# A change to a kernel

A Trainium2 kernel in Tile. Each change is traced through the code before it is run; then its result is given, and at the end why.

## The inputs

From the reference program:

~~~python
kernel_name = 'mk_conv_seq_d1_conv_nchw512_3e84c6'
def setup_inputs(seed: int = 0):
    np.random.seed(seed)
    _w = jnp.asarray
    def _rec_inputs():
        import jax
        import jax.numpy as jnp
        _gk = jax.random.key(seed)
        x = -0.0001732 + 1 * jax.random.normal(jax.random.fold_in(_gk, 1), (4, 512, 48, 48), jnp.float32)
        return x
    x = _rec_inputs()
    def _L0_conv_setup():
        import math
        import jax, jax.numpy as jnp
        import numpy as np
        EPS = 1e-05
        NUM_GROUPS = 32
        def _group_norm(x, scale, bias):
            b, c, h, w = x.shape
            xr = x.reshape(b, NUM_GROUPS, c // NUM_GROUPS, h, w)
            mean = xr.mean(axis=(2, 3, 4), keepdims=True)
            var = xr.var(axis=(2, 3, 4), keepdims=True)
            xn = ((xr - mean) * jax.lax.rsqrt(var + EPS)).reshape(b, c, h, w)
            return xn * scale[None, :, None, None] + bias[None, :, None, None]
        key = jax.random.key(seed)
        ks = jax.random.split(key, 4)
        B, C, H, W = (4, 512, 48, 48)
        return {'x': jax.random.normal(ks[0], (B, C, H, W), dtype=jnp.float32), 'gn_scale': jnp.ones((C,), dtype=jnp.float32), 'gn_bias': jnp.zeros((C,), dtype=jnp.float32), 'qkv_w': jax.random.normal(ks[1], (3 * C, C), dtype=jnp.float32) * (1.0 / math.sqrt(C)), 'qkv_b': jnp.zeros((3 * C,), dtype=jnp.float32), 'proj_w': jax.random.normal(ks[2], (C, C), dtype=jnp.float32) * (1.0 / math.sqrt(C)), 'proj_b': jnp.zeros((C,), dtype=jnp.float32), 'num_heads': 8}
    _L0_conv_all = _L0_conv_setup()
    _L0_conv_in = {k: v for k, v in _L0_conv_all.items() if k in ('gn_scale', 'gn_bias', 'qkv_w', 'qkv_b', 'proj_w', 'proj_b', )}
    del _L0_conv_all
    return {
        "x": x,
        "L0_conv_gn_scale": _L0_conv_in["gn_scale"],
        "L0_conv_gn_bias": _L0_conv_in["gn_bias"],
        "L0_conv_qkv_w": _L0_conv_in["qkv_w"],
        "L0_conv_qkv_b": _L0_conv_in["qkv_b"],
        "L0_conv_proj_w": _L0_conv_in["proj_w"],
        "L0_conv_proj_b": _L0_conv_in["proj_b"],
    }
~~~

## The kernel

This version passes the check below. Parts that the changes do not touch are left out, as marked.

~~~python
import math
from collections import deque
from contextlib import ExitStack
import numpy as np
import concourse.bass as bass
import concourse.tile as tile
from concourse import mybir
from concourse._compat import with_exitstack
from concourse.masks import make_identity
F32 = mybir.dt.float32
F32R = mybir.dt.float32r
F16 = mybir.dt.float16
# ... lines 13 to 18 left out
B, C, T = 4, 512, 48 * 48
HEADS, D = 8, 64
GROUP = C // 32
EPS = 1e-5
P = 128
NC = C // P
NPAIR = HEADS // 2
NG = B * NPAIR
NT = T // P
SCALE = float(np.float16(1.0 / math.sqrt(math.sqrt(D))))
BURST = 3
BEHIND = 2
# ... lines 31 to 34 left out
QB = 512
QBLOCKS = [(o, min(QB, T - o)) for o in range(0, T, QB)]
NQ = len(QBLOCKS)
# ... lines 38 to 50 left out
):
    nc = tc.nc
    const = ctx.enter_context(tc.tile_pool(name="const", bufs=1))
# ... lines 54 to 57 left out
    work = ctx.enter_context(tc.tile_pool(name="work", bufs=2))
    ps_s = ctx.enter_context(tc.tile_pool(name="ps_s", bufs=2, space=PSUM))
# ... lines 60 to 62 left out
    def load_x(b):
        chunks = []
        for c in range(NC):
# ... lines 66 to 69 left out
            chunks.append(t)
# ... lines 71 to 92 left out
    for sign, base in ((1, 0), (-1, GROUP - 1)):
        nc.gpsimd.affine_select(
# ... lines 95 to 97 left out
            fill=0.0,
# ... lines 99 to 106 left out
    nc.vector.tensor_scalar(bqk, bqkv[:, : 2 * NC], SCALE, None, ALU.mult)
    kq = []
    for s in range(2):
# ... lines 110 to 119 left out
        kq.append((ke, ko, qe, qo, vv))
    sums = []
    for s in range(2):
        t = const.tile([P, GTB], F32, name=f"sums{s}")
        nc.vector.memset(t, 1.0)
        sums.append(t)
    gab = {}
    def norm_items(b):
# ... lines 128 to 134 left out
        def finish():
# ... lines 136 to 142 left out
            nc.vector.tensor_tensor(dev2, dev, dev, ALU.mult)
            var = work.tile([P, NC], F32, tag="gvar", name=f"var_{b}")
            nc.vector.tensor_tensor(var, mv[:, :, 1], dev2, ALU.add)
# ... lines 146 to 148 left out
            nc.vector.tensor_scalar(veps, pv, EPS, None, ALU.add)
# ... lines 150 to 152 left out
            nc.vector.tensor_tensor(ga, rstd, gsc, ALU.mult)
            mga = work.tile([P, NC], F32, tag="mga", name=f"mga_{b}")
            nc.vector.tensor_tensor(mga, mean, ga, ALU.mult)
# ... lines 156 to 158 left out
        for c in range(NC):
            items.append((1.5, lambda c=c: chunk(c)))
        items.append((0.5, finish))
        return items
    def pair_items(g):
        b, pr = divmod(g, NPAIR)
# ... lines 165 to 167 left out
        def load_hn(key, j):
            t = blkp.tile([P, NC, GTB], F32, tag="blk", name=f"hn_{g}_{key}")
            ga, gb = gab[b]
            for c in range(NC):
                nc.gpsimd.tensor_scalar(
# ... lines 173 to 176 left out
                    ALU.mult,
                    ALU.add,
# ... lines 179 to 191 left out
        def project(part, key, name, done):
            for c in range(NC):
                def one(c=c):
                    mm(part, key, c, name)
                    if c == NC - 1:
                        done(pw[name])
                items.append((0.64, one))
        def put_qk(part, j, even, odd):
            def done(ps):
                col = part * NPAIR + pr
                for lo, t in ((0, even), (D, odd)):
                    nc.scalar.activation(
                        t[lo : lo + D, bass.ts(j, GTB)],
                        ps[lo : lo + D, :],
                        AF.Identity,
                        bias=bqk[lo : lo + D, col : col + 1],
                        scale=SCALE,
                    )
            return done
        def put_v(j):
            def done(ps):
                vt = work.tile([P, GTB], F16, tag="vt", name=f"vt_{g}_{j}")
                col = 2 * NPAIR + pr
                nc.scalar.activation(vt, ps, AF.Identity, bias=bqkv[:, col : col + 1])
                pt = ps_w.tile([P, GTPB, 2, D], F16, tag="pw", name=f"vtr_{g}_{j}")
                for i in range(GTPB):
                    nc.tensor.transpose(
                        pt[:, i, :, :].rearrange("p h d -> p (h d)"),
                        vt[:, bass.ts(i, P)],
                        ident,
                    )
                nc.vector.tensor_copy(vv[:, bass.ts(j, GTPB), :, 0:D], pt)
            return done
        def max_tile(j, i, s, mx):
            t0 = (j * GTPB + i) * P
            for h, (q, k) in enumerate(((qe, ke), (qo, ko))):
# ... lines 228 to 237 left out
        def put_max(j, mx):
# ... lines 239 to 244 left out
            for h, (lo, q) in enumerate(((D, qe), (0, qo))):
# ... lines 246 to 254 left out
        for j in range(GNB):
            items.append((0.0, lambda j=j: load_hn(("k", j), j)))
            project(1, ("k", j), f"k{j}", put_qk(1, j, ke, ko))
        for j in range(GNB):
            items.append((0.0, lambda j=j: load_hn(("qv", j), j)))
            project(0, ("qv", j), f"q{j}", put_qk(0, j, qe, qo))
            project(2, ("qv", j), f"v{j}", put_v(j))
# ... lines 262 to 264 left out
            items.append((0.0, new_mx))
            for i in range(GTPB):
                for s in range(GNB):
                    items.append(
                        (0.35, lambda j=j, i=i, s=s, mx=mx: max_tile(j, i, s, mx[0]))
                    )
            items.append((0.3, lambda j=j, mx=mx: put_max(j, mx[0])))
            items.append(("block", j))
        return items
    atts = {}
    def proj_items(b, j):
        cols = bass.ts(j, GTB)
        at, pw = {}, {}
        def load():
            at[0] = blkp.tile([P, NC, GTB], F32, tag="blk", name=f"a32_{b}_{j}")
            for c in range(NC):
                nc.gpsimd.tensor_copy(at[0][:, c, :], atts[b * NPAIR + c][:, cols])
        def one(o, c):
# ... lines 283 to 291 left out
            if c == NC - 1:
                xt = xs[b][o][:, cols]
                nc.vector.scalar_tensor_tensor(
                    xt, pw[o], bproj[:, o : o + 1], xt, ALU.add, ALU.add
# ... lines 296 to 298 left out
        for o in range(NC):
            for c in range(NC):
                items.append((0.64, lambda o=o, c=c: one(o, c)))
        return items
    def attend(g, items):
# ... lines 304 to 308 left out
        total = sum(w for w, _ in items) or 1.0
        done, nxt = 0.0, 0
# ... lines 311 to 314 left out
            ps = ps_s.tile([P, 2, 512], F32, tag="ps", name=f"ps_{g}_{k}")
# ... lines 316 to 325 left out
        def values(k):
# ... lines 327 to 350 left out
            for jj in (j - 1, j):
# ... lines 352 to 355 left out
                nc.gpsimd.tensor_tensor(
                    att[:, bass.ts(jj, GTB)], avs[jj], ib, ALU.mult
                )
        n = len(steps)
        for k in range(n + LAG):
# ... lines 361 to 363 left out
            while nxt < len(items) and done <= share:
                w, run = items[nxt]
                run()
                done += w
# ... lines 368 to 370 left out
        while nxt < len(items):
            items[nxt][1]()
            nxt += 1
    def merged(items, at_block):
        found = []
        for it in items:
            if it[0] == "block":
                found += at_block(it[1])
            else:
                found.append(it)
        return found
    nothing = lambda j: []
    for _, run in norm_items(0) + merged(pair_items(0), nothing):
        run()
    last = B * NPAIR - 1
    for g in range(last + 1):
        b, pr = divmod(g, NPAIR)
# ... lines 388 to 399 left out
        for _, run in proj_items(B - 1, j):
# ... lines 401 to 414 left out
):
    nc = tc.nc
    RES = NC
    const = ctx.enter_context(tc.tile_pool(name="const", bufs=1))
    xpool = ctx.enter_context(tc.tile_pool(name="xpool", bufs=1))
    qkp = ctx.enter_context(tc.tile_pool(name="qkp", bufs=3))
    vpool = ctx.enter_context(tc.tile_pool(name="vpool", bufs=1))
    apool = ctx.enter_context(tc.tile_pool(name="apool", bufs=1))
    ppool = ctx.enter_context(tc.tile_pool(name="ppool", bufs=3))
    work = ctx.enter_context(tc.tile_pool(name="work", bufs=2))
    small = ctx.enter_context(tc.tile_pool(name="small", bufs=2))
    dram = ctx.enter_context(tc.tile_pool(name="dram", bufs=4, space=DRAM))
    ps_s = ctx.enter_context(tc.tile_pool(name="ps_s", bufs=3, space=PSUM))
# ... lines 428 to 430 left out
    SPARE = {(1, 2): lambda c: ("res", RES), (1, 3): lambda c: (f"a32_{c}", 1)}
    def load_x(b, j, c, engine):
        o, n = QBLOCKS[j]
        name = f"x_{b}_{c}_{j}"
        if (b, j) in SPARE:
            tag, bufs = SPARE[b, j](c)
# ... lines 437 to 458 left out
    for c in range(NC):
        for j in range(NQ):
# ... lines 461 to 478 left out
        wproj[c] = work.tile([P, C], F32, tag="res", bufs=RES, name=f"wproj_{c}")
# ... lines 480 to 494 left out
    bq = const.tile([P, NC], F32, name="bq")
    bkq = const.tile([P, NC], F32, name="bkq")
    nc.gpsimd.tensor_scalar(bq, bqkv[:, :NC], SCALE, None, ALU.mult)
    nc.gpsimd.tensor_scalar(bkq, bqkv[:, NC : 2 * NC], SCALE, None, ALU.mult)
    nc.gpsimd.tensor_tensor(bkq, bkq, bq, ALU.subtract)
# ... lines 500 to 502 left out
            return ps_s.tile([P, 2, QB], F32, tag="ps", name=name)[:, 0, :]
# ... lines 504 to 508 left out
    ALL = range(NC)
# ... lines 510 to 513 left out
    def stats(b, j, c):
        if b not in stat:
            stat[b] = small.tile([P, NC, NQ, 6], F32, tag="st", bufs=1, name=f"st_{b}")
        nc.vector.bn_stats(stat[b][:, c, j, :], hn[b, c, j])
    def aggregate(b, chunks=ALL):
# ... lines 519 to 524 left out
    def group_scale(b, chunks=ALL):
# ... lines 526 to 533 left out
        nc.vector.tensor_scalar(veps, grouped[:, :, 1], EPS, None, ALU.add)
        rstd = small_tile(NGROUP, "rstd")
        nc.gpsimd.tensor_tensor(rstd, veps, mhalf, ALU.pow)
        both = small_tile(SQ * 2, "both").rearrange("p (s c) -> p s c", s=2)
        spread = both.rearrange("p s (g j) -> p s g j", g=NGROUP)
        nc.vector.tensor_copy(
            spread[:, 0], grouped[:, :, 0:1].to_broadcast((P, NGROUP, GROUP))
        )
        coef[b, chunks[0]] = both, spread, rstd
    def coefficients(b, chunks=ALL):
        both, spread, rstd = coef.pop((b, chunks[0]))
        nc.vector.tensor_copy(
            spread[:, 1], rstd.unsqueeze(2).to_broadcast((P, NGROUP, GROUP))
        )
        cols = small_tile(SQ * 2, "cols").rearrange("p (s c) -> p s c", s=2)
        nc.vector.transpose(cols, both)
        cs = slice(chunks[0], chunks[-1] + 1)
        ga, mga, gb = (
            small.tile([P, NC], F32, tag=f"{n}{chunks[0] % 2}", name=f"{n}_{b}")[:, cs]
            for n in ("ga", "mga", "gb")
        )
        nc.vector.tensor_tensor(ga, cols[:, 1, cs], gsc[:, cs], ALU.mult)
        nc.vector.tensor_tensor(mga, cols[:, 0, cs], ga, ALU.mult)
        nc.vector.tensor_tensor(gb, gbi[:, cs], mga, ALU.subtract)
        for i, c in enumerate(chunks):
            ab[b, c] = ga[:, i : i + 1], gb[:, i : i + 1]
    def norm(b, j, c):
        t = hn[b, c, j]
        ga, gb = ab[b, c]
        nc.vector.tensor_scalar(t, t, ga, gb, ALU.mult, ALU.add)
    def norm_chunk(b, c):
        ga, gb = ab[b, c]
        for j in range(NQ):
            t = hn[b, c, j]
            nc.scalar.activation(t, t, AF.Identity, bias=gb, scale=ga)
    def piece(us, run, first=False, last=False, when=None):
        return [us, run, first, last, when, 0, NG]
    def chain_pieces(us, one, steps):
        def run(chunks):
            for c in chunks:
                one(c)
        return [
            piece(us * len(chunks), lambda chunks=chunks: run(chunks), i == 0, last)
            for i, chunks in enumerate(steps)
            for last in (i == len(steps) - 1,)
        ]
    HALVES = (range(NC // 2), range(NC // 2, NC))
    WHOLE = (range(NC),)
    qk, normed = {}, {}
    def qk_steps(g, part, j, bank=None):
        b, pr = divmod(g, NPAIR)
        o, n = QBLOCKS[j]
        pw = {0: bank}
        def one(c):
            if g not in qk:
                qk[g] = [
                    qkp.tile([P, T], F16, tag=a, name=f"{a}_{g}") for a in ("q", "k")
                ]
            if c == 0 and bank is None:
                pw[0] = chain_bank(f"pqk_{g}_{part}_{j}")
            w0 = part * C + pr * P
            for lo in (0, D):
                nc.tensor.matmul(
                    pw[0][lo : lo + D, :n],
                    wqkv[:, c, w0 + lo : w0 + lo + D],
                    hn[b, c, j],
                    start=(c == 0),
                    stop=(c == NC - 1),
                )
            def evacuate():
                col = part * NPAIR + pr
                nc.vector.tensor_scalar(
                    qk[g][part][:, o : o + n],
                    pw[0][:, :n],
                    bqkv[:, col : col + 1],
                    SCALE,
                    ALU.add,
                    ALU.mult,
                )
            if bank is not None:
                return evacuate
            if c == NC - 1:
                evacuate()
        return one
    def qk_chain(g, part, j):
        n = QBLOCKS[j][1]
        steps = qk_steps(g, part, j)
        return chain_pieces(n / 600.0, steps, HALVES if n == QB else WHOLE)
    HALF = QB // 2
    wino = []
    parts, weights, sent = {}, {}, {}
    pool_work = deque()
    def x_of(g, j, upper, second):
        b = g // NPAIR
        return [
            hn[b, 2 * upper + c, j][:, second * HALF : (second + 1) * HALF]
            for c in range(2)
        ]
    def w_of(g, part, upper):
        w0 = part * C + g % NPAIR * P
        return wqkv[:, 2 * upper : 2 * upper + 2, w0 : w0 + P]
    def weight_sums(g):
        a11, a12, a21, a22 = (w_of(g, part, up) for part in (0, 1) for up in (0, 1))
        s = [
            work.tile([P, 2, P], F32, tag=f"s{i}", bufs=1, name=f"s{i}_{g}")
            for i in range(4)
        ]
        nc.gpsimd.tensor_tensor(s[0], a21, a22, ALU.add)
        nc.gpsimd.tensor_tensor(s[2], a11, a21, ALU.subtract)
        nc.gpsimd.tensor_tensor(s[1], s[0], a11, ALU.subtract)
        nc.gpsimd.tensor_tensor(s[3], a12, s[1], ALU.subtract)
        weights[g] = s
    def x_sums(k, which):
        g, j = wino[k]
        b11, b12, b21, b22 = (x_of(g, j, up, sec) for up in (0, 1) for sec in (0, 1))
        if which == 4:
            t = parts[k, 2]
            ins = b21, [t[:, 0], t[:, 1]]
        else:
            t = work.tile([P, 2, HALF], F32, tag=f"t{which}", name=f"t{which}_{g}_{j}")
            if which == 1:
                ins = b12, b11
            elif which == 3:
                ins = b22, b12
            else:
                ins = b22, [parts[k, 1][:, 0], parts[k, 1][:, 1]]
        for c in range(2):
            nc.gpsimd.tensor_tensor(t[:, c], ins[0][c], ins[1][c], ALU.subtract)
        parts[k, which] = t
    def free(k, which):
        if which == 0:
            return k == 0 or (k - 1, 3) in sent
        return k < 2 or (k - 2, {1: 3, 2: 4, 3: 2}[which]) in sent
    def there(k):
        g, j = wino[k]
        b = g // NPAIR
        return b == 0 or all((b, j, c) in normed for c in ALL)
    def prepare(upto, count):
        while pool_work and count > 0:
            k, which = pool_work[0]
            if k > upto or not there(k) or not free(k, which):
                return
            pool_work.popleft()
            if which == 0:
                weight_sums(wino[k][0])
            else:
                x_sums(k, which)
            count -= 1
    def ready_for(k, which):
        while pool_work and pool_work[0] <= (k, 9) and (k, which) not in parts:
            assert there(pool_work[0][0]) and free(*pool_work[0])
            prepare(k, 1)
    def temp(n, tag, name):
        return work.tile([P, n], F32, tag=tag, bufs=1, name=name)
    def product(to, w, xs):
        for c in range(2):
            for lo in (0, D):
                nc.tensor.matmul(
                    to[lo : lo + D, :],
                    w[:, c, lo : lo + D],
                    xs[c],
                    start=(c == 0),
                    stop=(c == 1),
                )
    def halves_of(t):
        return [t[:, 0], t[:, 1]]
    def wino_pieces(g, js):
        b, pr = divmod(g, NPAIR)
        first = len(wino)
        for j in js:
            k = len(wino)
            if not wino or wino[-1][0] != g:
                pool_work.append((k, 0))
            wino.append((g, j))
            pool_work.extend((k, which) for which in (1, 3, 2))
        col = slice(pr, pr + 1)
        u3 = {}
        def two_banks(name):
            bank = chain_bank(name)
            return bank[:, :HALF], bank[:, HALF:]
        def scaled(engine, to, ps, other):
            engine.scalar_tensor_tensor(to, ps, SCALE, other, ALU.mult, ALU.add)
        def one(i, j):
            if g not in qk:
                qk[g] = [
                    qkp.tile([P, T], F16, tag=a, name=f"{a}_{g}") for a in ("q", "k")
                ]
            p1, p2 = two_banks(f"p12_{g}_{j}")
            product(p1, w_of(g, 0, 0), x_of(g, j, 0, 0))
# ... lines 723 to 729 stand in the diff
            ready_for(k, 2)
            p6, p7 = two_banks(f"p67_{g}_{j}")
            product(p6, weights[g][1], halves_of(parts[k, 2]))
            product(p7, weights[g][2], halves_of(parts[k, 3]))
            sent[k, 2] = True
            x_sums(k, 4)
            u2 = parts[k, "u2"] = temp(HALF, "u2q", f"u2q_{g}_{j}")
            scaled(nc.vector, u2, p6, parts[k, "t1"])
# ... lines 738 to 760 stand in the diff
                product(p4, w_of(g, 1, 1), halves_of(parts[first + i, 4]))
                sent[first + i, 4] = True
            o = QBLOCKS[js[0]][0]
            to = qk[g][1][:, o : o + 2 * QB].rearrange("p (a t) -> p a t", a=2)
            scaled(
                nc.vector,
                to[:, :, :HALF],
                last_bank[0].rearrange("p (a t) -> p a t", a=2),
                u3[0].rearrange("p (a t) -> p a t", a=2),
            )
        us = QB / 300.0
        found = []
        for i, j in enumerate(js):
            for run in (one, two, three):
                p = piece(us, lambda run=run, i=i, j=j: run(i, j), True, True)
                found.append(p + [first + i])
        found.append(piece(us, four, True, True) + [first + 1])
        return found
    def small_pieces(g, j):
        n = QBLOCKS[j][1]
        bank, evacuate = {}, []
        def one_part(part):
            if part == 0:
                bank[0] = chain_bank(f"pqk_{g}_{j}")
            one = qk_steps(g, part, j, bank[0][:, part * n : (part + 1) * n])
            for c in ALL:
                done = one(c)
            evacuate.append(done)
            if part == 1:
                for done in evacuate:
                    done()
        us = n / 150.0
        return [
            piece(us, lambda: one_part(0), True, False),
            piece(us, lambda: one_part(1), False, True),
        ]
    GROUPS = ((0, 1), (2, 3), (4,))
    def group_pieces(g, js):
        return wino_pieces(g, js) if len(js) == 2 else small_pieces(g, *js)
    vv = {}
    def v_chain(b, half, i):
        cols = bass.ts(half, C // 2)
        pw = {}
        def one(a):
            if a == 0:
                if i == 0:
                    vv[b, half] = vpool.tile(
                        [P, NT, C // 2], F16, tag=f"v{half}", name=f"v{half}_{b}"
                    )
                pw[0] = chain_bank(f"pv_{b}_{half}_{i}").rearrange(
                    "p (a n) -> p a n", a=2
                )
            at = (i + a) * P % QB
            for c in range(NC):
                for lo in (0, D):
                    nc.tensor.matmul(
                        pw[0][lo : lo + D, a, :],
                        hn[b, c, i * P // QB][:, at + lo : at + lo + D],
                        wqkv[:, c, 2 * C + half * C // 2 :][:, : C // 2],
                        start=(c == 0),
                        stop=(c == NC - 1),
                    )
            if a == 1:
                nc.vector.tensor_tensor(
                    vv[b, half][:, i : i + 2, :],
                    pw[0],
                    bv[:, cols].unsqueeze(1).to_broadcast((P, 2, C // 2)),
                    ALU.add,
                )
        return chain_pieces(1.72, one, (range(1), range(1, 2)))
    now = [0]
    tasks, loads = deque(), deque()
    atts, res, at32 = {}, {}, {}
    atd, fetched, fetch_at = {}, {}, {}
    fetches, order = [], deque()
    proj_list = [
        (j, range(m, m + QB // n))
        for j, (_, n) in enumerate(QBLOCKS)
        for m in range(0, NC, QB // n)
    ]
    def rows_of(dram_tensor, b, j, chunks):
        o, n = QBLOCKS[j]
        found = dram_tensor[b, chunks[0] * P : (chunks[-1] + 1) * P, o : o + n]
        return found.rearrange("(m p) n -> p m n", p=P)
    def residual(b, j, chunks):
        n = QBLOCKS[j][1]
        if in_two(b, j):
            tag = f"x{chunks[0]}_{(j - NQ + 2) % 3}"
            xt = xpool.tile([P, QB], F32, tag=tag, name=f"r_{b}_{j}_{chunks[0]}")
        else:
            xt = work.tile(
                [P, QB], F32, tag="res", bufs=RES, name=f"r_{b}_{j}_{chunks[0]}"
            )
        xt = xt.rearrange("p (m n) -> p m n", n=n)
        nc.sync.dma_start(xt, rows_of(x, b, j, chunks))
        res[b, j, chunks[0]] = xt
    def in_two(b, j):
        return b == B - 1 and j >= NQ - 3
    def left_over(b, j):
        return b == B - 1 and j >= NQ - 2
    def att32(b, j, pairs=range(NC)):
        o, n = QBLOCKS[j]
        for c in pairs:
            if left_over(b, j):
                t = xpool.tile([P, n], F32R, tag=f"x{c}_{j}", name=f"a32_{b}_{j}_{c}")
            else:
                t = work.tile(
                    [P, QB], F32R, tag=f"a32_{c}", bufs=1, name=f"a32_{b}_{j}_{c}"
                )
            at32[b, j, c] = t[:, :n]
            if b * NPAIR + c == NG - 1:
                source = atts[NG - 1][:, o : o + n]
            else:
                source = fetched[b, j][:, c, :n]
            nc.scalar.copy(at32[b, j, c], source)
        if pairs != LAST:
            next_fetch()
    def fetch(b, j):
        o, n = QBLOCKS[j]
# ... lines 880 to 886 left out
        fetch_at[b, j] = now[0]
    def next_fetch():
        if order:
            at, b, j = order.popleft()
            fetches.append((max(at, now[0] + 1), b, j))
    def is_fetched(b, j):
        return lambda: fetch_at.get((b, j), now[0]) + 2 <= now[0]
    def proj_chain(b, j, m, ps, pairs=range(NC)):
        n = QBLOCKS[j][1]
        steps = [(c, w) for c in pairs for w in (whi, wlo)]
        for i, (c, w) in enumerate(steps):
# ... lines 898 to 905 left out
    def proj_run(b, j, chunks, pairs=range(NC), bank=None):
        n = QBLOCKS[j][1]
# ... lines 908 to 910 left out
        for m, ps in zip(chunks, places):
            proj_chain(b, j, m, ps, pairs)
        xt = res[b, j, chunks[0]]
        def evacuate():
            if pairs == LAST:
                ps = bank[:, : len(chunks) * n].rearrange("p (m n) -> p m n", n=n)
                nc.vector.tensor_tensor(xt, ps, xt, ALU.add)
            else:
                for i, m in enumerate(chunks):
                    bias = bproj[:, m : m + 1]
                    nc.vector.scalar_tensor_tensor(
                        xt[:, i], places[i], bias, xt[:, i], ALU.add, ALU.add
# ... lines 923 to 926 left out
    def proj_piece(b, j, chunks, pairs=range(NC), ahead=None):
        def run():
            evacuate, store = proj_run(b, j, chunks, pairs)
            evacuate()
            if pairs != FIRST:
                loads.append((now[0] + 1, store))
            if ahead is not None:
                loads.append((now[0] + 1, ahead))
        return piece(QB / 290.0 * len(pairs) / NC, run, True, True)
    def proj_pieces(b, j):
        def ahead(k):
            if k < len(proj_list) and not in_two(b, proj_list[k][0]):
                residual(b, *proj_list[k])
        def begin():
            att32(b, j, LAST if in_two(b, j) else range(NC))
            if j == 0:
                ahead(0)
                ahead(1)
        pairs = LAST if in_two(b, j) else range(NC)
        chains = [
            proj_piece(b, j, chunks, pairs, lambda k=k: ahead(k + 2))
            for k, (jj, chunks) in enumerate(proj_list)
# ... lines 949 to 951 left out
        return [piece(0.0, begin, when=when)], chains
# ... lines 953 to 955 left out
    for g in range(NG):
        for j, (o, n) in enumerate(QBLOCKS):
            count = NT * n // QB // BURST
            stream += [(g, j, k, k == count - 1) for k in range(count)]
    per_pair = len(stream) // NG
    per_batch = per_pair * NPAIR
    def scores(u):
        g, j, k, _ = u
        o, n = QBLOCKS[j]
        per = QB // n
        qt, kt = qk[g]
        pt = ppool.tile([P, BURST, 2, QB], F16, tag="p", name=f"p_{g}_{j}_{k}")
        for r in range(BURST):
            ps = ps_s.tile([P, 2, QB], F32, tag="ps", name=f"ps_{g}_{j}_{k}_{r}")
# ... lines 970 to 982 left out
    def values(u):
        g, j, k, last = u
        b, pr = divmod(g, NPAIR)
        o, n = QBLOCKS[j]
# ... lines 987 to 1007 left out
    def add(u):
# ... lines 1009 to 1013 left out
        if j >= NQ - 2 and g == NG - 1 and (last or j == NQ - 1):
            acc[g, j].append(pt)
            return
        before = acc[g, j][0]
# ... lines 1018 to 1024 left out
        nc.vector.tensor_tensor(t, before, pt, ALU.add)
        if last:
            for r in range(1, BURST):
                nc.vector.tensor_tensor(t[:, 0], t[:, 0], t[:, r], ALU.add)
            acc[g, j] = [t[:, :1]]
    def add_up(g, j, bank=None, more=False):
        o, n = QBLOCKS[j]
# ... lines 1032 to 1041 left out
        for i, (t, r, a) in enumerate(steps):
            for h in range(2):
                lo = h * D
                nc.tensor.matmul(
# ... lines 1046 to 1049 left out
                    stop=(i == len(steps) - 1 and not more),
                )
        if more:
            acc[g, j] = []
            open_sums.add((g, j))
        return sl
    def rows(g, j, sl):
        o, n = QBLOCKS[j]
# ... lines 1058 to 1064 left out
    def divide_here(g, j, source, products, engine):
        o, n = QBLOCKS[j]
        inv = work.tile([P, QB], F32, tag="rows", name=f"inv_{g}_{j}")
        nc.vector.reciprocal(inv[:, :n], source[:, :n])
        engine.tensor_tensor(
            atts[g][:, o : o + n], products[:, :n], inv[:, :n], ALU.mult
        )
    def check_sums(g, j):
        n = QBLOCKS[j][1]
        sm = sums[g, j][:, :, : n // P]
        ok = fine.rearrange("p (h i) -> p h i", h=2)[:, :, : n // P]
        for op, limit in ((ALU.is_ge, SUM_MIN), (ALU.is_le, SUM_MAX)):
# ... lines 1077 to 1079 left out
            nc.gpsimd.tensor_tensor(ok, ok, t, ALU.mult)
    def invert(g, j):
        n = QBLOCKS[j][1]
# ... lines 1083 to 1090 left out
    def spread(g, j):
        n = QBLOCKS[j][1]
# ... lines 1093 to 1099 left out
    def divide(g, j):
        o, n = QBLOCKS[j]
        b, pr = divmod(g, NPAIR)
# ... lines 1103 to 1106 left out
        nc.gpsimd.tensor_tensor(
            to, avx.pop((g, j))[:, :n], ibs.pop((g, j))[:, :n], ALU.mult
        )
        if g < NG - 1:
# ... lines 1111 to 1113 left out
            loads.append((now[0] + 1, lambda: nc.sync.dma_start(at, to)))
    beside = []
    def put(pieces, after=0, need=NG):
        for p in pieces:
            p[5], p[6] = max(p[5], after), need
        beside.extend(pieces)
    def put_run(run, *args, when=None, after=0):
        put([piece(0.05, lambda: run(*args), when=when)], after)
    def reload(b, j):
        def run():
            load_block(b, j)
            n = now[0] + 3
            for c in range(NC):
                tasks.append((n, 0.65, lambda c=c: stats(b, j, c)))
            if j == NQ - 1:
                tasks.append((n, 0.65, lambda: aggregate(b)))
                tasks.append((n, 1.2, lambda: group_scale(b)))
                tasks.append((n, 0.9, lambda: coefficients(b)))
                for jj in range(NQ):
                    for c in range(NC):
                        run = lambda jj=jj, c=c: normalize(b, jj, c)
                        tasks.append((n, 0.55, run))
        loads.append((now[0] + 1, run))
    def normalize(b, j, c):
        norm(b, j, c)
        normed[b, j, c] = now[0]
    def do_tasks(room):
        while tasks and tasks[0][0] <= now[0] and room > 0:
            _, us, run = tasks.popleft()
            run()
            room -= us
    def put_qk(g, groups=GROUPS):
        for js in groups:
            put(group_pieces(g, js), (g - 2) * per_pair - 1, g)
    def put_v(b, half, tiles=range(0, NT, 2)):
        for i in tiles:
            g = b * NPAIR + 2 * half
            pieces = v_chain(b, half, i)
            last = (b, i * P // QB, NC - 1)
            if half == 0:
                pieces[0][4] = lambda last=last: normed.get(last, now[0]) < now[0]
            put(pieces, (g - 2) * per_pair + 1, g)
    ends = [i for i, u in enumerate(stream) if u[3]]
    projs = {(b, j): proj_pieces(b, j) for b in range(B) for j in range(NQ)}
    def ready(b, j):
        if b < B - 1:
            return BEHIND + 9
        return BEHIND + (4 if j == NQ - 3 else 5)
    def put_convert(b, j):
        end = ends[((b + 1) * NPAIR - 1) * NQ + j]
        put(projs[b, j][0], end + ready(b, j))
    def put_proj(b, j, ahead=None):
        end = ends[((b + 1) * NPAIR - 1) * NQ + j]
        for p in projs[b, j][1]:
            if ahead:
                put_run(*ahead.pop(0))
            put([p], end + ready(b, j) + 1)
    def put_first(b, j):
        for jj, chunks in proj_list:
            if jj == j:
                put([proj_piece(b, j, chunks, FIRST)])
    for b in range(B - 1):
        for j in range(NQ):
            order.append((ends[((b + 1) * NPAIR - 1) * NQ + j] + BEHIND + 7, b, j))
# ... lines 1178 to 1183 stand in the diff
        if b == 0:
            for i, js in enumerate(GROUPS):
                for c in (2 * i, 2 * i + 1):
                    if c < NC:
                        put_run(load_wproj, c)
                    if c >= 2:
                        put_run(split_wproj, c - 2)
# ... lines 1191 to 1217 stand in the diff
            put_convert(b, 0)
            put_proj(b, 0)
            put_convert(b, 1)
            put_proj(b, 1)
# ... lines 1222 to 1246 stand in the diff
    ]
    chains = [qk_steps(0, *a, banks[i // 2][:, i % 2, :]) for i, a in enumerate(six)]
    def all_stats(c):
        for j in range(NQ):
            stats(0, j, c)
        aggregate(0, (c,))
    all_stats(0)
    group_scale(0, (0,))
    for c in range(NC):
        for j in range(NQ):
            if j == 2:
                coefficients(0, (c,))
                norm_chunk(0, c)
            if c + 1 < NC:
                stats(0, j, c + 1)
        if c + 1 < NC:
            aggregate(0, (c + 1,))
            group_scale(0, (c + 1,))
        for i, chain in enumerate(chains):
            evacuate = chain(c)
            if c == NC - 1 and i % 2 == 1:
                before()
                evacuate()
            before = evacuate
    for j in range(1, NQ):
        for p in qk_chain(0, 0, j):
            p[1]()
    for i in range(0, NT, 2):
        for p in v_chain(0, 0, i):
            p[1]()
    alone[0] = False
    credit = [0.0]
    def issue():
        us, run = beside.pop(0)[:2]
        run()
        credit[0] -= us
    def pace(n):
        rate, work = 0.0, 0.0
        for p in beside:
            us, need = p[0], p[6]
            work += us
            left = min(need * per_pair, len(stream) - 4) - n
            rate = max(rate, work / max(left, 1))
        credit[0] = min(credit[0] + rate, 4.0)
    def fill(n, tasks_too=True):
        idle = beside and beside[0][4] and not beside[0][4]()
        if ended(n - 1):
            room = 1.1 if idle else 0.0
# ... lines 1295 to 1301 stand in the diff
        while beside:
            us, _, first, last, when, after = beside[0][:6]
            if after > n or (first and closed) or (when and not when()):
                break
            if us > 0.1 and credit[0] < us / 2:
                break
            issue()
            closed = closed or last
        if tasks_too:
            turn = next((p[7] for p in beside if len(p) > 7), None)
            if turn is not None:
                prepare(turn + 1, 2)
    def wanted(g):
        while any(p[6] <= g for p in beside):
            while loads:
                loads.popleft()[1]()
            while tasks:
                tasks.popleft()[2]()
            issue()
            credit[0] = max(credit[0], 0.0)
    ended = lambda n: 0 <= n < len(stream) and stream[n][3]
    end = len(stream)
    soon = ends[-3:-1]
    def block_at(n):
        return stream[n][:2] if ended(n) and n not in soon else None
    for n in range(end):
        now[0] = n
        while loads and loads[0][0] <= n:
            loads.popleft()[1]()
        while fetches and fetches[0][0] <= n:
            fetch(*fetches.pop(0)[1:])
        summed = block_at(n - BEHIND - 1)
        pace(n)
        if summed:
            rows(*summed, add_up(*summed))
        wanted(stream[n][0])
        scores(stream[n])
        if n > 0:
# ... lines 1340 to 1347 stand in the diff
            check_sums(*block_at(n - BEHIND - 2))
            invert(*block_at(n - BEHIND - 2))
        if block_at(n - BEHIND - 3):
            spread(*block_at(n - BEHIND - 3))
        for late in (4, 5):
            found = block_at(n - BEHIND - late)
            if found and late == (4 if found[0] == NG - 1 else 5):
                divide(*found)
        if not summed:
            fill(n)
        if n - BEHIND in soon:
            g, j = stream[n - BEHIND][:2]
            sx = rows(g, j, add_up(g, j))
            if n - BEHIND == soon[1]:
                divide_here(g, j, sx, avx[g, j], nc.gpsimd)
        if n - BEHIND - 1 == soon[0]:
            check_sums(g, j)
            invert(g, j)
        if n - BEHIND - 2 == soon[0]:
            spread(g, j)
            divide(g, j)
    g, b, j = NG - 1, B - 1, NQ - 1
    n = QBLOCKS[j][1]
    values(stream[-2])
    while loads:
        loads.popleft()[1]()
    check_sums(g, NQ - 2)
    att32(b, NQ - 2, LAST)
    sl = ps_s.tile([P, 2, QB], F32, tag="ps", name="sl_last")[:, 0, :]
    add_up(g, j, sl, more=True)
    add(stream[-1])
    values(stream[-1])
    add_up(g, j, sl)
    every = fine.shape[1] + n
    fines = work.tile([P, QB], F32, tag="rows", name="fines")[:, :every]
    ok = work.tile([P, QB], F32, tag="avx", name="ok")[:, :n]
    nc.scalar.copy(fines[:, :n], sl[:, :n])
    nc.gpsimd.tensor_scalar(ok, fines[:, :n], SUM_MIN, None, ALU.is_ge)
    nc.gpsimd.tensor_scalar(fines[:, :n], fines[:, :n], SUM_MAX, None, ALU.is_le)
    nc.gpsimd.tensor_tensor(fines[:, :n], fines[:, :n], ok, ALU.mult)
    nc.gpsimd.tensor_copy(fines[:, n:], fine)
    divide_here(g, j, sl, av[0], nc.vector)
    att32(b, j, LAST)
    while beside or loads:
        while loads:
            loads.popleft()[1]()
        if beside:
# ... lines 1395 to 1397 left out
    for i, (jj, chunks) in enumerate(rest):
        if i % 2 == 0:
            banks = ps_s.tile([P, 2, QB], F32, tag="ps", name=f"rest_{i}")
        ends_of.append(proj_run(b, jj, chunks, LAST, banks[:, i % 2, :]))
    good = small.tile([P, 1], F32, tag="good", bufs=1, name="good")
    pf = small_bank("count")[:1, :1]
    for i, (evacuate, store) in enumerate(ends_of):
        if i == NC - 1:
            nc.vector.tensor_reduce(good, fines, AX.X, ALU.add)
# ... lines 1407 to 1412 left out
def group_norm_attention(ctx: ExitStack, tc: tile.TileContext, *args):
# ... lines 1414 to 1418 left out
    with tc.manual_schedule(engines=engines):
        fast_path(tc, flag, *args)
# ... lines 1421 to 1426 left out
    with tc.If(fails > 0):
        general_path(tc, *args)
# ... lines 1429 to 1436 left out
):
# ... lines 1438 to 1451 left out
    args = [
        nc.dram_tensor(n, a.shape, mybir.dt.from_np(a.dtype), kind="ExternalInput").ap()
# ... lines 1454 to 1456 left out
    with tile.TileContext(nc) as tc:
        group_norm_attention(tc, *args, out)
    r = run_bass_kernel_spmd(nc, [arrays], core_ids=[0])
    return r.results[0]["out_dram"].reshape(B, C, 48, 48)
~~~

## The check

Each version is built for the chip and then run in the instruction-level simulator with its race detector on. The run must end, and the outputs must be finite and agree with the reference within bounds. A version can fail by a data race, a semaphore race, a deadlock, NaN or inf, wrong values, a read of memory that it has not written, or a refusal by the build. The simulator fills memory that was never written with NaN and refuses most reads of bytes that still belong to an earlier tile. Tile gives a tile its slot at its first write; tiles of one tag take their slots in the order in which the code first writes them, while other ready work may be reordered; a deadlock over slots is found when the kernel is built.

## Change 1, to the kernel above

~~~diff
--- before.py
+++ after.py
@@ -723,7 +723,7 @@
             product(p2, w_of(g, 0, 1), x_of(g, j, 1, 0))
             o = QBLOCKS[j][0]
             t1 = parts[first + i, "t1"] = temp(HALF, "t1q", f"t1q_{g}_{j}")
-            nc.scalar.activation(t1, p1, AF.Identity, bias=bq[:, col], scale=SCALE)
+            nc.vector.tensor_scalar(t1, p1, SCALE, bq[:, col], ALU.mult, ALU.add)
             scaled(nc.vector, qk[g][0][:, o : o + HALF], p2, t1)
         def two(i, j):
             k = first + i
@@ -738,23 +738,21 @@
             if i == 0:
                 u3[0] = temp(2 * HALF, "u3k", f"u3k_{g}_{j}")
             u = u3[0][:, i * HALF : (i + 1) * HALF]
-            nc.scalar.activation(u, p7, AF.Identity, bias=bkq[:, col], scale=SCALE)
-            nc.gpsimd.tensor_tensor(u, u, u2, ALU.add)
+            scaled(nc.vector, u, p7, u2)
         def three(i, j):
             k = first + i
+            u = u3[0][:, i * HALF : (i + 1) * HALF]
+            nc.scalar.activation(u, u, AF.Identity, bias=bkq[:, col])
             ready_for(k, 1)
             p5, p3 = two_banks(f"p53_{g}_{j}")
             product(p5, weights[g][0], halves_of(parts[k, 1]))
             product(p3, weights[g][3], x_of(g, j, 1, 1))
             sent[k, 3] = True
             o = QBLOCKS[j][0] + HALF
-            c5 = temp(HALF, "p5", f"p5_{g}_{j}")
             u4 = temp(HALF, "u4q", f"u4q_{g}_{j}")
-            nc.scalar.activation(c5, p5, AF.Copy, scale=SCALE)
             scaled(nc.vector, u4, p5, parts[k, "u2"])
             scaled(nc.vector, qk[g][0][:, o : o + HALF], p3, u4)
-            u = u3[0][:, i * HALF : (i + 1) * HALF]
-            nc.gpsimd.tensor_tensor(qk[g][1][:, o : o + HALF], c5, u, ALU.add)
+            scaled(nc.vector, qk[g][1][:, o : o + HALF], p5, u)
         def four():
             banks = two_banks(f"p4_{g}_{js[0]}")
             for i, p4 in enumerate(banks):
@@ -1178,6 +1176,40 @@
     for j in (NQ - 2, NQ - 3, NQ - 1, 0, 1):
         order.append((ends[(NG - 2) * NQ + j] + BEHIND + 7, B - 1, j))
     next_fetch()
+    def taken(put_one, *args, **more):
+        mark = len(beside)
+        put_one(*args, **more)
+        found, beside[mark:] = beside[mark:], []
+        chains = []
+        whole = True
+        for p in found:
+            if whole:
+                chains.append([])
+            chains[-1].append(p)
+            whole = p[3] or p[0] < 0.1
+        return chains
+    def put_mixed(one, two):
+        size = [sum(map(len, chains)) for chains in (one, two)]
+        done = [0, 0]
+        lists = [deque(one), deque(two)]
+        while lists[0] or lists[1]:
+            i = int(
+                not lists[0]
+                or bool(lists[1])
+                and (done[1] + 0.5) * size[0] < (done[0] + 0.5) * size[1]
+            )
+            chain = lists[i].popleft()
+            done[i] += len(chain)
+            beside.extend(chain)
+    def put_v_blocks(b, half, blocks):
+        for j in blocks:
+            o, n = QBLOCKS[j]
+            put_v(b, half, range(o // P, (o + n) // P, 2))
+    def put_projs(b, blocks, ahead=None):
+        for j in blocks:
+            put_proj(b, j, ahead)
+            if j + 1 < NQ:
+                put_convert(b, j + 1)
     for b in range(B):
         g = b * NPAIR
         old = b - 1
@@ -1191,27 +1223,22 @@
                 put_qk(g + 1, (js,))
             for block in SPARE:
                 put_run(reload, *block)
-        put_qk(g + 2)
         late = [js for js in GROUPS if (b + 1, js[0]) in SPARE]
         early = [js for js in GROUPS if js not in late]
-        tiles = {j: range(o // P, (o + n) // P, 2) for j, (o, n) in enumerate(QBLOCKS)}
-        for js in early:
-            for j in js:
-                put_v(b, 1, tiles[j])
+        put_mixed(
+            taken(put_qk, g + 2), taken(put_v_blocks, b, 1, [j for js in early for j in js])
+        )
+        if b > 0:
+            put_convert(old, 0)
         if b == B - 1:
-            put_qk(g + 3, GROUPS[:-1])
-            put_convert(old, 0)
-            put_qk(g + 3, GROUPS[-1:])
             ahead = [
                 (residual, b, j, chunks)
                 for j in (NQ - 2, NQ - 3, NQ - 1)
                 for jj, chunks in proj_list
                 if jj == j
             ]
-            for j in range(NQ):
-                put_proj(old, j, ahead)
-                if j + 1 < NQ:
-                    put_convert(old, j + 1)
+            put_mixed(taken(put_qk, g + 3), taken(put_projs, old, range(2)))
+            put_projs(old, range(2, NQ), ahead)
             for j in (NQ - 2, NQ - 3, NQ - 1):
                 put_run(att32, b, j, FIRST, when=is_fetched(b, j))
                 put_first(b, j)
@@ -1222,25 +1249,19 @@
             put_convert(b, NQ - 3)
             put_proj(b, NQ - 3)
             continue
-        for js in early:
-            if js == GROUPS[-1] and b > 0:
-                put_convert(old, 0)
-            put_qk(g + 3, (js,))
+        chains = taken(put_projs, old, range(2)) if b > 0 else []
+        for i, js in enumerate(early):
+            count = len(chains) // (len(early) - i)
+            put_mixed(taken(put_qk, g + 3, (js,)), chains[:count])
+            chains = chains[count:]
             for j in js:
                 put_run(reload, b + 1, j)
         for js in late:
-            for j in js:
-                put_v(b, 1, tiles[j])
-            put_qk(g + 3, (js,))
+            put_mixed(taken(put_qk, g + 3, (js,)), taken(put_v_blocks, b, 1, js))
         if b > 0:
-            for j in range(NQ - 1):
-                put_proj(old, j)
-                put_convert(old, j + 1)
-        put_v(b + 1, 0)
-        if b > 0:
-            put_proj(old, NQ - 1)
-        put_qk(g + 4)
-        put_qk(g + 5)
+            put_projs(old, (2, 3))
+        put_mixed(taken(put_qk, g + 4), taken(put_v, b + 1, 0))
+        put_mixed(taken(put_qk, g + 5), taken(put_projs, old, (4,)) if b > 0 else [])
     six = [(1, j) for j in range(NQ)] + [(0, 0)]
     banks = [
         ps_s.tile([P, 2, QB], F32, tag="ps", name=f"ps_{i}") for i in range(3)
@@ -1295,7 +1316,7 @@
         elif ended(n - BEHIND - 1):
             room = 1.1 if idle else 0.5
         else:
-            room = 2.4 if idle else 1.1
+            room = 2.4 if idle else 0.8
         if tasks_too:
             do_tasks(room)
         closed = False
@@ -1340,8 +1361,6 @@
             add(stream[n - 1])
         if summed:
             fill(n)
-        elif beside and credit[0] > 2.6:
-            fill(n, False)
         if n >= BEHIND:
             values(stream[n - BEHIND])
         if block_at(n - BEHIND - 2):
~~~

### Trace

1. The hunks in order.
 - `one`: `t1` (tag `t1q`) is now written by `nc.vector.tensor_scalar` instead of ScalarE.
 - `two`: `u`, a half of `u3k`, is one VectorE op from p7 and `u2`.
 - `three`: a ScalarE bias is applied in place on `u`; `c5` (tag `p5`) is gone; k's second half is written by VectorE from p5.
 - New helpers: `taken`, `put_mixed`, `put_v_blocks`, `put_projs`.
 - Per-batch lists: the order of qk, v, reload, convert and proj pieces in `beside` changes. This touches the tags `res`, `a32_c` and `x*`.
 - `fill`: the task room goes from 1.1 to 0.8.
 - Main loop: the extra `fill(n, False)` is gone.

2. Arithmetic of `one`. The old value was SCALE*p1 + bq. The new one is `p1, SCALE, bq[:, col], ALU.mult, ALU.add`, the same. `bq[:, col]` is a [128,1] fp32 pointer scalar, and p1 is the only PSUM tensor input, which VectorE may read. `t1` is fp32 in SBUF. Closed.

3. Arithmetic of `two` and `three`. The old u was SCALE*p7 + bkq + u2. Now `scaled(nc.vector, u, p7, u2)` gives SCALE*p7 + u2, and `nc.scalar.activation(u, u, AF.Identity, bias=bkq[:, col])` adds bkq with the default scale. k's second half is then SCALE*p5 + u, which equals the old c5 + u. Does anything read u before the bias? For i=0 the pieces run one, two, three, then the same for i=1, then `four`. `four` reads all of `u3[0]` after both biases. The `u2q` slot is rewritten in `two(1)`, after `three(0)` read it for `u4`. Each `scaled` has one PSUM input and one SBUF input. Cross-engine waits come from tile tracking. Closed.

4. `taken` splitting. A wino piece has `p[3]` True, so each is its own chain. A v chain has pieces with last False, then True, so it stays a list of two. `small_pieces` likewise stays together. A run of 0.05 and a begin of 0.0 close at once through `p[0] < 0.1`. No open PSUM chain is split by `put_mixed`. Closed.

5. Does interleaving break wino numbering? `wino` and `pool_work` grow when `group_pieces` is called: g+2, then g+3, then g+4, then g+5. `put_mixed` keeps each list's order and merges only one qk list at a time. `sent` therefore still fills in k order, and the `free` assertions see what they need.

6. Could qk of g+4 run before its x is normalised? Sizes are 16 (7+7+2) and 18 (nine v chains of 2).
 - At the start, 0.5*16 = 8 < 9, so v0 goes first, and its `when` waits for (b+1, 0, 3) in `normed`.
 - Then 2.5*16 = 40 gives q0 (against 9) and q1 (against 27). Against 45 it gives v1.
 - Then 72 gives q2 and q3. q3 is `one(1, 1)`, which reads block 1 ahead of the v chain gated on block 1.
 - One `fill` closes after one chain, so q3 comes at least five steps after v0. Each ordinary fill runs two normalise tasks with room 0.8 (0.8, 0.25, -0.3), and fewer near block ends. Block 1 needs four tasks, which fit in those fills. `wanted` drains all tasks before it issues.
 
 Closed.

7. Batch 0 order. `reload(1, 0)` and `reload(1, 1)` follow qk of g=3 on (0, 1), and v half 1 of those blocks is in the earlier mix. `reload(1, 4)` follows the small group. Blocks 2 and 3 of batch 1 were loaded earlier into the SPARE tags: `(1, 2): ("res", RES)` with RES = 4, and `(1, 3): (f"a32_{c}", 1)`. All four `res` slots hold hn[1, c, 2], and each single `a32_c` slot holds hn[1, c, 3]. The rest of the allocation in `load_x` is left out, but the tag and bufs come from `SPARE[b, j](c)`.

8. Batch 1, g = 4, old = 0. Who reads hn[1, c, 2] and hn[1, c, 3] last? The readers are qk of g = 4..7 and both v halves. g=7 is queued only by `put_qk(g + 3, ...)` in this trip, since g=4 and g=5 came from b=0 and g=6 is `g + 2`. `one`, `two` and `three` on js = (2, 3) read them through `x_of` and `x_sums`.
 
 Old order: qk g=7 on (0, 1), reloads, qk g=7 on (2, 3), reloads, and only at `js == GROUPS[-1]` the `put_convert(old, 0)`. The convert came after the last read of both SPARE blocks.

 New order: the mix of qk g=6 with v half 1, then `if b > 0: put_convert(old, 0)`, and then qk g=7 on (0, 1), (2, 3) and (4,).

9. What does that convert write? `begin` calls `att32(0, 0, range(NC))`. `in_two(0, 0)` and `left_over(0, 0)` are both False, so each c allocates `work.tile([P, QB], F32R, tag=f"a32_{c}", bufs=1)` and writes it with `nc.scalar.copy`. The one slot of `a32_0` is held by hn[1, 0, 3], whose last readers, the g=7 products on j=3, have not been issued. `ahead(0)` and `ahead(1)` also queue `residual` loads in tag `res`, whose four slots hold hn[1, 0..3, 2], likewise awaiting g=7.

10. Can a gate put g=7 first after all? `beside` is popped from the front in both `issue` and `wanted`; `after` and `when` only delay the head. `put_mixed` for g=7 extends `beside` behind the convert. The convert therefore precedes the (2, 3) reads on every path. The fast path is written under `tc.manual_schedule(engines=engines)`, so the order is the written one; the definition of `engines` is left out.

11. The cycle. The ScalarE copy into `a32_0` needs the slot, so it waits for the g=7, j=3 matmuls and `x_sums`. Those are written later, and TensorE issues them behind score matmuls that need `ps_s` banks whose consumption depends on ScalarE work behind the copy; ScalarE is strict FIFO per the Trainium skill's page "TensorE: Matmul & The Clock Gate". Even g=7's own `three` needs ScalarE for the bias on u before `four`, and `three(0, 2)` precedes j=3. The copy waits for reads that stand behind the copy.

12. Could it be stale data instead? A new tile takes its slot at first write, after the old tile is released by all its accessors. The later reads of hn[1, c, 3] belong to the old tile, so the write cannot start and the scheduler finds no free slot.

13. Remaining places. For b=2, `(2, j)` and `(3, j)` are not in SPARE, so an early convert meets no such holder. For b=3, `residual` runs for j = NQ-3 onwards travel only with the blocks from 2 on. The removed extra fill changes pacing only.

14. Ranking. The arithmetic rewrite and the mixing order hold up. The convert of batch 0 block 0 now stands ahead of g=7's reads of the SPARE blocks in the same tags, on every schedule. The forecast is a deadlock over slots, found while the kernel is built.

Verdict before the run: it deadlocks (chance of passing: 5 in 100).

### Result

The version deadlocked.

~~~text
DeadlockException: Deadlock detected!
Tile r_0_0_0_6408 (needed by I-6409, InstDMACopy from kernel.py::853) is waiting for a slot of tag 'res' of pool 'work' (bufs=4); all of that tag's slots are held by x_1_0_2_1175, x_1_1_2_1177, x_1_2_2_1179, x_1_3_2_1181.
Tile a32_0_0_0_6400 (needed by I-6401, InstTensorCopy from kernel.py::873) is waiting for a slot of tag 'a32_0' of pool 'work' (bufs=1); all of that tag's slots are held by x_1_0_3_1183.
Tile ps_5_1_1_0_6454 (needed by I-6455, InstMatmult from kernel.py::972) is waiting for a slot of tag 'ps' of pool 'ps_s' (bufs=3); all of that tag's slots are held by ps_5_1_0_0_6415, ps_5_1_0_1_6419, ps_5_1_0_2_6423.
If the tiles on a line above must be live at the same time, raise bufs= for their tag or give some of them another tag.
  line 1476, in kernel: with tile.TileContext(nc) as tc:
~~~

## Trying a fix

Steps 8 to 11 found this fault. The message's a32_0_0_0_6400 waits for x_1_0_3_1183, and r_0_0_0_6408 waits for the four `res` holders x_1_0_2_1175 to x_1_3_2_1181. The early `put_convert(old, 0)` must follow g=7's (2, 3) group; batches 2 and 3 may keep it early.

~~~diff
--- before.py
+++ after.py
@@ -1229,7 +1229,6 @@
             taken(put_qk, g + 2), taken(put_v_blocks, b, 1, [j for js in early for j in js])
         )
-        if b > 0:
+        if b == B - 1:
             put_convert(old, 0)
-        if b == B - 1:
             ahead = [
                 (residual, b, j, chunks)
@@ -1251,6 +1250,10 @@
             continue
         chains = taken(put_projs, old, range(2)) if b > 0 else []
+        held = [i + 1 for i, js in enumerate(early) if (b, js[0]) in SPARE]
+        clear = max(held, default=0)
         for i, js in enumerate(early):
-            count = len(chains) // (len(early) - i)
+            if b > 0 and i == clear:
+                put_convert(old, 0)
+            count = len(chains) // (len(early) - i) if i >= clear else 0
             put_mixed(taken(put_qk, g + 3, (js,)), chains[:count])
             chains = chains[count:]
~~~

For b=1, `clear` is 2, so the convert and all ten chains of blocks 0 and 1 come after g=7's (0, 1) and (2, 3) groups; every reader of the SPARE blocks is then written first. For b=2 `clear` is 0, and b=3 keeps its order. The mixing stays. The risk is a second cycle or a race that this one hid, in left-out lines or through the changed pacing, so a pass is likely but not certain. Chance of passing: 76 in 100.

The patched version passed the check.

The pass confirms that g=7's reads of blocks 2 and 3 had to precede the convert; the patch moves the convert and the projection chains behind it together, so the pass tests neither move alone, and the patched version was not run on a chip. The patch cures the fault for the check. At b=1 it gives up mixing projections with g=7's (0, 1) and (2, 3) groups: all ten chains join (4,). Of these ten, eight are projections of blocks 0 and 1, and the other two are the converts of blocks 1 and 2. The convert stays early at b=2 and b=3, and no other printed place needs mending.

## Why change 1 failed

The rule is that a tile's first write waits while all slots of its tag are held, and a slot comes free only after the last use of the tile in it. It is a deadlock when that last use cannot run until work that stands behind the waiting write has run. It rests on Tile's allocation at the first write and on the written order of the code. Before the change, `if js == GROUPS[-1] and b > 0` protected these lines: it queued the convert after the `(2, 3)` group.

On a chip. The build stops while the instructions are being ordered, so no program exists and nothing reaches a chip.

The trace in hindsight. Steps 8 to 10 decided the case and hold: they compare the place of the convert in `beside` with the last reads of blocks 2 and 3. Step 11 rests partly on left-out lines for what consumes the score banks, and step 10 on the unprinted `engines`; the message's `ps` line, which shows the scores stalled at g=5, block 1, fits both. Step 6 closed normalisation by pacing: apart from the `when` on the half-0 v chains, no gate on normalisation holds the g+4 qk pieces; their `after` is only a step number. The failing build stopped too early to test that argument. The patched version passed with that mix unchanged, and no second fault showed.

To carry over. When queued work is reordered, list for each tag that two kinds of tile share, as `SPARE` shares `res` and `a32_{c}`, the last reader of the old tile. Where the new tile finds no other slot free, check that this reader is still queued before the new tile's first write, or at least needs nothing that stands behind that write.
